# A change to a kernel

A Trainium2 kernel in Tile. Each change is traced through the code before it is run; then its result is given, and at the end why.

## The inputs

From the reference program:

~~~python
kernel_name = 'mk_perceiver_d2_seqx_r2_9e5c8c'
~~~

The reference program's inputs, by name, type and shape:

~~~text
x: float32 [8, 64, 512]
ctx_1024: float32 [8, 1601, 512]
mask_BxS2_bf1: bool [8, 1601]
L0_xattn_Wq: float32 [1024, 512]
L0_xattn_Wkv: float32 [2048, 512]
L0_xattn_Wout: float32 [512, 1024]
L0_xattn_b_out: float32 [512]
L0_attn_q_w: float32 [1024, 512]
L0_attn_k_w: float32 [256, 512]
L0_attn_v_w: float32 [256, 512]
L0_attn_o_w: float32 [512, 1024]
L0_attn_dw_r: float32 [512, 1, 7]
L0_attn_pw_r: float32 [512, 512]
L0_attn_dw_i: float32 [512, 1, 7]
L0_attn_pw_i: float32 [512, 512]
L0_attn_gate_w: float32 [512, 512]
L0_attn_alpha_raw: float32 [1]
L0_ffn_W_proj: float32 [512, 512]
L0_ffn_b_proj: float32 [512]
L0_ffn_W_gate: float32 [512, 8]
L0_ffn_W1: float32 [8, 512, 2048]
L0_ffn_b1: float32 [8, 2048]
L0_ffn_ln1_g: float32 [8, 2048]
L0_ffn_ln1_b: float32 [8, 2048]
L0_ffn_W2: float32 [8, 2048, 512]
L0_ffn_b2: float32 [8, 512]
L0_ffn_ln_g: float32 [512]
L0_ffn_ln_b: float32 [512]
L1_xattn_Wq: float32 [512, 512]
L1_xattn_bq: float32 [512]
L1_xattn_Wk: float32 [512, 512]
L1_xattn_bk: float32 [512]
L1_xattn_Wv: float32 [512, 512]
L1_xattn_bv: float32 [512]
L1_xattn_Wp: float32 [512, 512]
L1_xattn_bp: float32 [512]
L1_xattn_q_gamma: float32 [32]
L1_xattn_q_beta: float32 [32]
L1_xattn_k_gamma: float32 [32]
L1_xattn_k_beta: float32 [32]
L1_attn_Wq: float32 [512, 512]
L1_attn_Wk: float32 [512, 512]
L1_attn_Wv: float32 [512, 512]
L1_attn_u: float32 [16, 32]
L1_attn_v: float32 [16, 32]
L1_attn_Wo: float32 [512, 512]
L1_attn_bo: float32 [512]
L1_ffn_w1: float32 [2048, 512]
L1_ffn_b1: float32 [2048]
L1_ffn_w2: float32 [512, 2048]
L1_ffn_b2: float32 [512]
~~~

## The kernel

This version passes the check below. Parts that the changes do not touch are left out, as marked.

~~~python
import functools
from contextlib import ExitStack
import numpy as np
import concourse.bass as bass
import concourse.tile as tile
from concourse import mybir
from concourse.bass import ds, ts
from concourse.masks import make_identity
F32 = mybir.dt.float32
BF16 = mybir.dt.bfloat16
U8 = mybir.dt.uint8
U32 = mybir.dt.uint32
# ... lines 13 to 15 left out
PSUM = bass.MemoryType.PSUM
DRAM = bass.MemoryType.DRAM
P = 128
B, S, D = 8, 64, 512
NT = B * S // P
DC = D // P
# ... lines 22 to 28 left out
class Ctx:
    def __init__(self, tc, pool):
# ... lines 31 to 33 left out
        self.ident = pool.tile([P, P], F32, tag="ident", name="ident")
# ... lines 35 to 37 left out
    def copy(self, out, in_):
        self.turn += 1
        if self.turn % 2:
            self.nc.vector.tensor_copy(out, in_)
        else:
            self.nc.scalar.copy(out, in_)
# ... lines 44 to 60 left out
    def normalizer(self, pool, x, known=None):
        _, mv, rstd = known or self.statistics(pool, x)
# ... lines 63 to 89 left out
NK = len(KT)
# ... lines 91 to 93 left out
NPAIR = LAST // 2
# ... lines 95 to 102 left out
def l0_xattn(K, x, d, ternary):
    tc, nc = K.tc, K.nc
    with ExitStack() as es:
        wp = es.enter_context(tc.tile_pool(name="a_w", bufs=1))
        cp = es.enter_context(tc.tile_pool(name="a_ctx", bufs=NPAIR))
# ... lines 108 to 121 left out
        zp = es.enter_context(tc.tile_pool(name="a_z", bufs=1))
# ... lines 123 to 171 left out
        def piece(shape, name):
            return zp.tile([P, 1024], F32, tag="piece", name=name, bufs=2).rearrange(
                "p (a b) -> p a b", b=shape[-1]
            )
        REST = (NT - 1) * P
        def columns_of(norm, n):
            xnT = zp.tile([P, DC, REST], F32, tag="xnT", name="xnT")
            for t in range(n):
                xn = zp.tile([P, D], F32, tag="xn", name="xn")
                norm(t, xn)
                ps = ps_m.tile([P, DC, P], F32, tag="mm", name="xt_ps")
                for c in range(DC):
                    nc.tensor.transpose(ps[:, c, :], xn[:, ts(c, P)], K.ident)
                K.copy(xnT[:, :, ts(t, P)], ps)
            return xnT
        def keys_side(pair, c, wk, qT):
            for h in range(2):
                nc.tensor.matmul(
                    pair[h], lhsT=wk[ds(h * H2, H2), ts(c, P)], rhs=qT[ds(h * H2, H2), :], start=True, stop=True
                )
        def keys_side_of_rest(xnT):
            for g in range(NG):
# ... lines 194 to 197 left out
                ps = ps_m.tile([P, HALF], F32, tag="mm", name="q_ps")[:, :REST]
# ... lines 199 to 203 left out
                for c in range(DC):
                    pair = [ps_m.tile([P, HALF], F32, tag="mm", name="qk_ps")[:, :REST] for _ in range(2)]
                    keys_side(pair, c, w[:, 1, :], qT)
                    stage = zp.tile([P, B - 2, 2, S], F32, tag="stage", name="stage", bufs=2)
                    for h in range(2):
                        K.copy(stage[:, :, h, :], pair[h].rearrange("p (b q) -> p b q", q=S))
# ... lines 210 to 215 left out
        def some(n):
            for _ in range(n):
# ... lines 218 to 233 left out
        m8 = wp.tile([B * NK, P], U8, tag="m8", name="m8")
        m32 = wp.tile([B * NK, P], F32, tag="m32", name="m32")
# ... lines 236 to 238 left out
        place = [tp.tile([P, 4, 3, QH], F32, tag="pt", name="stage").rearrange("p a b q -> p (a b q)") for _ in range(2)]
        qk = wp.tile([P, DC, HALF], F32, tag="qk", name="qk")
        qT = piece([NG, P], "qT")
        def keys_side_of_first(j):
            n = j + 1
            for i in range(NG // 2):
                g = j * (NG // 2) + i
                pair = [(ps_m.tile([P, DC, 2, S], F32, tag="mm", name="qk_ps") if j else bank([P, DC, 2, S], "qk_ps")) for _ in range(2)]
                for c in range(DC):
                    keys_side([ps[:, c].rearrange("p b q -> p (b q)") for ps in pair], c, wk[:, g, :], qT[:, g, :])
                k, at = divmod((0, 4)[j] + n * i, 6)
                stage = place[k][:, ds(at * DC * P, n * DC * P)].rearrange("p (b c h q) -> p b c h q", b=n, c=DC, h=2)
                for h in range(2):
                    if j:
                        K.copy(stage[:, :, :, h, :], pair[h].rearrange("p c b q -> p b c q"))
                    else:
                        K.copy(qk[:, :, ds(g * P + h * S, S)], pair[h][:, :, 0, :])
                        K.copy(stage[:, 0, :, h, :], pair[h][:, :, 1, :])
# ... lines 257 to 261 left out
        for j in range(2):
# ... lines 263 to 273 left out
            if j == 0:
                for _ in keys_side_of_first(0):
# ... lines 276 to 279 left out
        ps = ps_m.tile([P, B * NK], F32, tag="mm", name="m_ps")
        nc.tensor.transpose(ps, m32, K.ident[: B * NK, : B * NK])
        nc.vector.tensor_scalar(
            bias.rearrange("p b k -> p (b k)"), ps, 1.0, -MASKED, ALU.subtract, ALU.mult
# ... lines 284 to 289 left out
                ternary.scales(ps_m.tile([P, 16], F32, tag="mm", name="w_ps"), ones[:, 0:1])
# ... lines 291 to 293 left out
        class Run:
            def __init__(self):
                self.before = None
            def add(self, mul, take):
# ... lines 298 to 322 left out
            def fourth(self):
                if self.before:
                    mul, take, x_, _ = self.before
# ... lines 326 to 331 left out
        class Scores:
# ... lines 333 to 335 left out
            def keep(self, out, ps):
                nc.scalar.copy(out, ps)
            p1 = u2 = p5 = keep
            def sum(self, j, n, ps, other):
                nc.vector.scalar_tensor_tensor(
                    self.s[:, self.k + j, ts(n, QH)], ps, self.bias[j], other, ALU.add, ALU.add
# ... lines 342 to 352 left out
        def scores(b, qkt, ctxT):
# ... lines 354 to 356 left out
            right = {
# ... lines 358 to 360 left out
            ps = ps_m.tile([P, HALF], F32, tag="mm", name="s_ps")
# ... lines 362 to 365 left out
            for i in range(NPAIR):
                def mul(ps, n, start, i=i):
                    for e in range(2):
                        nc.tensor.matmul(
                            ps,
                            lhsT=ctxT[i][:, Quarters.LEFT[n], ts(e, P)],
                            rhs=right[n][:, e, :],
# ... lines 373 to 376 left out
                run.add(mul, Scores(s, m, b, i))
# ... lines 378 to 380 left out
        def top_of(m):
            ps = ps_m.tile([P, 4, P], F32, tag="mm", name="m_ps")
            for i in range(4):
                nc.tensor.transpose(ps[:, i, :], m[:, ts(i, P)], K.ident)
            top = tp.tile([P, 4], F32, tag="top", name="top")
            nc.vector.tensor_reduce(top, ps, AX.X, ALU.max)
            ps = ps_m.tile([P, HALF], F32, tag="mm", name="top_ps")
            for i in range(4):
                nc.tensor.matmul(
                    ps[:, ts(i, P)], lhsT=top[:, i : i + 1].to_broadcast([P, P]), rhs=K.ident, start=True, stop=True
                )
            return ps
        def softmax(s, top):
            parts = []
            for k in (LAST, *range(0, LAST, 2)):
                n = min(2, NK - k)
                nc.vector.tensor_sub(s[:, k : k + n], s[:, k : k + n], top.unsqueeze(1).to_broadcast([P, n, HALF]))
# ... lines 398 to 413 left out
        class Mixed:
# ... lines 415 to 418 left out
            def keep(self, out, ps, h, n):
                if self.first:
                    nc.scalar.copy(out, ps)
# ... lines 422 to 427 left out
            def p5(self, out, ps):
                if self.first:
                    w = ps_m.tile([P, HALF], F32, tag="mm", name="w_ps")[:, :QH]
                    self.tail(w, 1, 1, True)
                    nc.scalar.copy(out, w)
# ... lines 433 to 445 left out
            def c21(self, ps):
                if self.first:
                    self.tail(ps, 1, 0, False)
                    nc.scalar.copy(self.of(1, 0), ps)
                else:
                    nc.vector.tensor_add(self.of(1, 0), ps, self.of(1, 0))
        def attend(half, s, soft, ctx, o):
# ... lines 453 to 457 left out
            for part, right in enumerate(parts):
                pairs = range(3 * part, 3 * part + 3)
                for m in range(2):
                    def mul(ps, n, start, m=m, pairs=pairs, right=right):
                        for i, pair in enumerate(pairs):
                            nc.tensor.matmul(
                                ps,
                                lhsT=ctx[pair][:, Quarters.LEFT[n], ts(m, P)],
                                rhs=right[n][:, i, :],
# ... lines 467 to 479 left out
                    run.add(mul, Mixed(a, m, part == 0, tail))
                    some(2 * part)
# ... lines 482 to 484 left out
            sums = ps_m.tile([P, NG // 2, S], F32, tag="mm", name="sum_ps")
            for h in range(2):
                nc.tensor.matmul(sums[ds(h * H2, H2)], lhsT=ones, rhs=total4[:, :, h, :], start=True, stop=True)
            rs = tp.tile([P, NG // 2, S], F32, tag="rs", name="rs", bufs=1)
            nc.vector.reciprocal(rs, sums)
            ps = ps_m.tile([P, NG // 2, S], F32, tag="mm", name="v_ps")
            for g in range(NG // 2):
                for c in range(DC):
                    for h in range(2):
                        nc.tensor.matmul(
                            ps[ds(h * H2, H2), g, :],
                            lhsT=wvT[:, c, ds(g * P + h * H2, H2)],
# ... lines 497 to 501 left out
        def project_out(t, o):
            ps = ps_m.tile([P, D], F32, tag="mm", name="o_ps")
            for k in range(0, NG, 3):
                n = min(3, NG - k)
                w = cp.tile([P, 7, QH], F32, tag="pair", name="wo")[:, :6, :]
# ... lines 507 to 511 left out
                nc.sync.dma_start(w, d["L0x_Wo"][ds(k * P, n * P), :].rearrange("(g p) n -> p g n", p=P))
# ... lines 513 to 515 left out
                        ps, lhsT=o[:, g].rearrange("p b q -> p (b q)"), rhs=w[:, i, :], start=g == 0, stop=g == NG - 1
                    )
            nc.vector.tensor_add(x[:, t, :], x[:, t, :], bo)
            nc.vector.tensor_add(x[:, t, :], x[:, t, :], ps)
        o = tp.tile([P, NG, 2, S], F32, tag="o", name="o", bufs=1)
        before = None
        for step in range(2 * B + 1):
            if step < 2 * B:
                b, half = divmod(step, 2)
                if step:
                    now, ctxT = queries_of(b, half), load_columns(b)
                    if half == 0:
                        nc.sync.dma_start(
                            ctxT_tail[:, :, :TAIL], d["ctxT"][b, :, LAST * P :].rearrange("(c p) n -> p c n", p=P)
                        )
                s, m = scores(b, now, ctxT)
                top = top_of(m)
                if step == 1:
                    between = keys_side_of_rest(columns_of(norm_rest, NT - 1))
            if before:
                b0, half0 = divmod(step - 1, 2)
                attend(half0, *before, load_rows(b0), o[:, :, b0 % 2, :])
                if half0 and b0 + 1 < B:
                    nc.sync.dma_start(ctx_tail[:TAIL], d["ctx"][b0 + 1, LAST * P :, :])
            if step < 2 * B:
                before = s, softmax(s, top)
            aside(step)
            if step == 3:
                some(5 * NG)
            if step and step % 4 == 0:
                project_out(step // 4 - 1, o)
                if step < 2 * B:
                    o = tp.tile([P, NG, 2, S], F32, tag="o", name="o", bufs=1)
NLOW = 4
NHIGH = 29
KS = 7
PADL = NHIGH + KS - 1
def fourier_constants():
    n = np.arange(S)
    f = np.arange(S // 2 + 1)
    ang = 2 * np.pi * ((f[:, None] * n[None, :]) % S) / S
    fwd = np.stack([np.cos(ang), -np.sin(ang)])
    w = np.where((f == 0) | (f == S // 2), 1.0, 2.0)[:, None] / S
# ... lines 559 to 577 stand in the diff
        for part in range(2):
            low[b, :, b, part] = fwd[part, :NLOW].T
            ilow[b, part, :, b] = inv[part, :NLOW]
    group = np.arange(64) // NLOW
# ... lines 582 to 591 stand in the diff
    }
    return {k: v.astype(np.float32) for k, v in f32.items()}
# ... lines 594 to 624 stand in the diff
        xl = bp.tile([64, D], F32, tag="xl", name="xl")
        ps = pm.tile([P, D], F32, tag="mm", name="xl_ps")
# ... lines 627 to 640 stand in the diff
        for g in range(NG):
            for c in range(DC):
                nc.tensor.matmul(
                    ps[:, g, :], lhsT=qw[:, c, ts(g, P)], rhs=xlT[:, c, :], start=c == 0, stop=c == DC - 1
                )
# ... lines 646 to 651 stand in the diff
            for c in range(DC):
                nc.tensor.matmul(
# ... lines 654 to 684 stand in the diff
        pT = bp.tile([P, 4, P], F32, tag="pT", name="pT")
        ps = pm.tile([P, 4, P], F32, tag="mm", name="pT_ps")
# ... lines 687 to 696 stand in the diff
                ps[:64],
                lhsT=pT[:, n // 2, ds(64 * (n % 2), 64)],
                rhs=ow[:, n // 2, n % 2, :],
                start=n == 0,
# ... lines 701 to 708 stand in the diff
                src = xc[:, c, part].rearrange("p t b l -> p (t b) l")
                for j in range(KS):
                    w = dw[:, c, part, j : j + 1]
                    if j == 0:
                        nc.vector.tensor_scalar_mul(y, src[:, :, ds(j, NHIGH)], w)
# ... lines 714 to 756 stand in the diff
    m = pool.tile([P, NG], F32, tag="sm_m", name="sm_m")
    rs = pool.tile([P, NG], F32, tag="sm_rs", name="sm_rs")
    nc.vector.tensor_reduce(m, s, AX.X, ALU.max)
    nc.vector.tensor_sub(s, s, m.unsqueeze(2).to_broadcast(shape))
    nc.scalar.activation(s, s, AF.Exp)
    nc.vector.tensor_reduce(m, s, AX.X, ALU.add)
    nc.vector.reciprocal(rs, m)
    return rs
def pairs_attend(K, pool, psum, s, rs, vs, e, shared):
    nc = K.nc
    pT = pool.tile([64, NG, P], F32, tag="pa_pT", name="pa_pT")
    for g in range(0, NG, 4):
        ps = psum.tile([P, 4, P], F32, tag="mm", name="pa_t")
        for i in range(4):
            nc.tensor.transpose(ps[:64, i, :], s[:, g + i, :], K.ident)
        K.copy(pT[:, ds(g, 4), :], ps[:64])
    o = pool.tile([P, NG, e], F32, tag="pa_o", name="pa_o")
    ps = psum.tile([P, NG, 64], F32, tag="mm", name="pa_ps")
    for g in range(NG):
        nc.tensor.matmul(ps[:, g, :], lhsT=pT[:, g, :], rhs=vs[g], start=True, stop=True)
    own_heads(K, o, ps, rs, e, shared)
    return o
def own_heads(K, o, ps, rs, e, shared=False):
    if shared:
        K.nc.vector.tensor_mul(o, ps, rs.unsqueeze(2).to_broadcast([P, NG, e]))
        return
    for h in range(2):
        r = ds(64 * h, 64)
        K.nc.vector.tensor_mul(
            o[r], ps[r, :, ds(e * h, e)], rs[r].unsqueeze(2).to_broadcast([64, NG, e])
        )
E_ = 8
HID = 2048
CAP = 128
def routing_constants():
    i = np.arange(P)
    return {
        "c_before": (i[:, None] < i[None, :]).astype(np.float32),
        "c_slot": np.broadcast_to(i.astype(np.float32), (P, P)),
        "c_zero": np.zeros((P, D), np.float32),
        "c_order": np.broadcast_to((E_ - np.arange(E_)).astype(np.float32), (P, NT, E_)),
    }
# ... lines 799 to 801 left out
        self.K, self.pool, self.d = K, pool, d
        self.more = None
# ... lines 804 to 827 left out
def l0_ffn(K, x, d, experts, slots, done, ahead):
    tc, nc = K.tc, K.nc
    with ExitStack() as es:
        wp = es.enter_context(tc.tile_pool(name="c_w", bufs=1))
        bp = es.enter_context(tc.tile_pool(name="c_b", bufs=1))
        lp = es.enter_context(tc.tile_pool(name="c_l", bufs=2))
        experts.more = es.enter_context(tc.tile_pool(name="c_m", bufs=experts.MORE))
        ph = es.enter_context(tc.tile_pool(name="c_psh", bufs=4, space=PSUM))
        pt = es.enter_context(tc.tile_pool(name="c_pst", bufs=2, space=PSUM))
        pm = es.enter_context(tc.tile_pool(name="c_psm", bufs=2, space=PSUM))
        def weight(name, shape, src):
            t = wp.tile(shape, F32, tag=name, name=name)
            nc.scalar.dma_start(t, src)
            return t
        wg = experts.wg
        bpj = weight("L0f_bp", [P, D], bcast_rows(d["L0f_bp"]))
        before = weight("c_before", [P, P], d["c_before"])
        slot = weight("c_slot", [P, P], d["c_slot"])
        order = weight("c_order", [P, NT, E_], d["c_order"])
        g1 = weight("L0f_g1", [P, E_, 16], d["L0f_g1"])
        be1 = weight("L0f_be1", [P, E_, 16], d["L0f_be1"])
        lg = weight("L0f_lg", [P, D], bcast_rows(d["L0f_lg"]))
        lb = weight("L0f_lb", [P, D], bcast_rows(d["L0f_lb"]))
        ones = wp.tile([P, P], F32, tag="ones", name="ones")
        nc.gpsimd.memset(ones, 1.0)
        xf = bp.tile([P, NT, D], F32, tag="xf", name="xf")
        key = bp.tile([P, NT], F32, tag="key", name="key")
        index = bp.tile([P, NT], U32, tag="index", name="index")
        with tc.tile_pool(name="c_q", bufs=1) as qp:
            wpj = experts.wpj
            xn = qp.tile([P, NT, D], F32, tag="xn", name="xn")
            xT = qp.tile([P, DC, B * S], F32, tag="xT", name="xT")
            K.layernorm(lp, x, xn)
            K.tokens_to_columns(pt, "t", xn, xT)
            for t in range(NT):
                ps = pm.tile([P, D], F32, tag="mm", name="xf_ps")
# ... lines 864 to 866 left out
            xfT = qp.tile([P, DC, B * S], F32, tag="xT", name="xfT")
            K.tokens_to_columns(pt, "t", xf, xfT)
            logit = qp.tile([P, NT, E_], F32, tag="logit", name="logit")
            ps = pm.tile([P, NT, E_], F32, tag="mm", name="logit_ps")
# ... lines 871 to 877 left out
            wide = top.unsqueeze(2).to_broadcast([P, NT, E_])
            one = qp.tile([P, NT, E_], F32, tag="one", name="one")
            nc.vector.tensor_reduce(top, logit, AX.X, ALU.max)
            nc.vector.tensor_tensor(one, logit, wide, ALU.is_equal)
            nc.vector.tensor_mul(one, one, order)
            nc.vector.tensor_reduce(top, one, AX.X, ALU.max)
            nc.vector.tensor_tensor(one, one, wide, ALU.is_equal)
            ps = pm.tile([P, NT * E_], F32, tag="mm", name="rank_ps")
            earlier = qp.tile([P, NT, E_], F32, tag="earlier", name="earlier")
# ... lines 887 to 894 left out
            nc.vector.tensor_reduce(place_in, rank, AX.X, ALU.add)
            nc.vector.tensor_scalar(top, top, -float(CAP), float(CAP * E_), ALU.mult, ALU.add)
            nc.vector.tensor_add(key, top, place_in)
            nc.vector.tensor_scalar(place_in, place_in, float(CAP), float(2 * CAP * E_), ALU.is_ge, ALU.mult)
# ... lines 899 to 905 left out
        rp = es.enter_context(tc.tile_pool(name="c_r", bufs=2))
        for t in range(NT):
            nc.gpsimd.tensor_add(x[:, t, :], x[:, t, :], lb)
        def gather(e):
            b1 = rp.tile([P, HID], F32, tag="b1", name="b1")
            b2 = rp.tile([P, D], F32, tag="b2", name="b2")
            nc.scalar.dma_start(b1, bcast_rows(d["L0f_b1"][e]))
            nc.scalar.dma_start(b2, bcast_rows(d["L0f_b2"][e]))
            tok = rp.tile([P, DC, CAP], F32, tag="tok", name="tok")
            ps = pm.tile([P, DC, CAP], F32, tag="mm", name="tok_ps")
            rows = rp.tile([P, NT, P], F32, tag="rows", name="rows")
            if e > 1:
                nc.scalar.dma_start(rows, slots[ts(e, CAP), :].rearrange("p (c n) -> p c n", n=P))
                for c in range(DC):
                    nc.tensor.transpose(ps[:, c, :], rows[:, c, :], K.ident)
            else:
                for t in range(NT):
                    nc.vector.tensor_scalar(
                        rows[:, t, :], slot, float(CAP * e), key[:, t : t + 1], ALU.add, ALU.is_equal
# ... lines 925 to 932 left out
        class Hidden:
            def __init__(self, e, got):
                self.e, (self.tok, self.b1, self.b2) = e, got
                self.w1, self.w2 = experts.held.pop(e)
                self.h = rp.tile([P, HID], F32, tag="h", name="h")
                self.st = rp.tile([P, 4, 6], F32, tag="st", name="st")
                self.hT = rp.tile([P, 16, CAP], F32, tag="hT", name="hT")
            def block(self, n):
                h = self.h[:, ts(n, 512)]
                ps = ph.tile([P, 512], F32, tag="h", name="h_ps")
# ... lines 943 to 948 left out
            def norm(self):
                mv = rp.tile([P, 2], F32, tag="mv", name="mv")
                var = rp.tile([P, 1], F32, tag="var", name="var")
                rstd = rp.tile([P, 1], F32, tag="rstd", name="rstd")
                nc.vector.bn_aggr(mv, self.st.rearrange("p n s -> p (n s)"))
                K.rsqrt(rstd, mv[:, 1:2], 1.0, EPS, var)
                nc.vector.tensor_scalar(self.h, self.h, mv[:, 0:1], rstd, ALU.subtract, ALU.mult)
            def turn(self, n):
                ps = pt.tile([P, 4, CAP], F32, tag="t", name="hT_ps")
                for i in range(4):
                    f = 4 * n + i
                    nc.tensor.transpose(ps[:, i, :], self.h[:, ts(f, P)], K.ident)
                    nc.scalar.activation(
                        self.hT[:, f, :], ps[:, i, :], AF.Gelu,
                        bias=be1[:, self.e, f : f + 1], scale=g1[:, self.e, f : f + 1],
                    )
            def out(self):
                ps = pm.tile([P, D], F32, tag="mm", name="oe_ps")
# ... lines 967 to 970 left out
                oe = rp.tile([P, D], F32, tag="oe", name="oe")
# ... lines 972 to 974 left out
        now, after = Hidden(0, gather(0)), gather(1)
# ... lines 976 to 997 left out
        o = bp.tile([P, NT, D], F32, tag="xf", name="o")
# ... lines 999 to 1005 left out
        for t in range(NT):
            _, mv, rstd = K.statistics(lp, o[:, t : t + 1, :], functools.partial(K.root, lp))
            nc.vector.scalar_tensor_tensor(o[:, t, :], o[:, t, :], mv[:, 0, 0:1], lg, ALU.subtract, ALU.mult)
            nc.vector.scalar_tensor_tensor(x[:, t, :], o[:, t, :], rstd[:, 0:1], x[:, t, :], ALU.mult, ALU.add)
DH = 32
def center_weights(K, pool, w, name):
    nc = K.nc
    for c in range(w.shape[1]):
        m = pool.tile([P, 16], F32, tag=name, name=name)
        w3 = w[:, c, :].rearrange("p (h e) -> p h e", e=DH)
        nc.vector.tensor_reduce(m, w3, AX.X, ALU.add)
        nc.vector.tensor_scalar_mul(m, m, 1.0 / DH)
        nc.vector.tensor_sub(w3, w3, m.unsqueeze(2).to_broadcast([P, 16, DH]))
class Ahead:
    def __init__(self, K, d, keys, queries):
        self.K, self.d, self.pool, self.queries = K, d, keys, queries
    def load(self):
        nc, d = self.K.nc, self.d
        def weight(pool, name, shape, src):
            t = pool.tile(shape, F32, tag=name, name=name)
            nc.sync.dma_start(t, src)
            return t
        def chunks(src):
            return src.rearrange("(c p) n -> p c n", p=P)
        self.wk = weight(self.pool, "L1x_WkT", [P, DC, D], chunks(d["L1x_WkT"]))
        self.bk = weight(self.pool, "L1x_bk", [P, DC], d["L1x_bk"])
        self.across = weight(self.pool, "c_center", [P, P], d["c_center"])
        self.wq = weight(self.queries, "L1x_WqT", [P, DC, D], chunks(d["L1x_WqT"]))
        self.bq = weight(self.queries, "L1x_bq", [P, D], bcast_rows(d["L1x_bq"]))
        self.ctxT = [
            weight(self.queries, f"ctxT{i}", [P, DC, n], chunks(d["ctxT"][0, :, k0 : k0 + n])) for i, (k0, n) in enumerate(CK[:2])
        ]
    def center(self):
        for w in self.wk, self.wq, self.bq.unsqueeze(1):
            center_weights(self.K, self.pool, w, "mean")
def scale_heads(K, pool, y):
# ... lines 1042 to 1047 left out
    nc.vector.tensor_reduce(v, sq.rearrange("p (h e) -> p h e", e=DH), AX.X, ALU.add)
    K.root(pool, r, v, 1.0 / DH, EPS, v)
    nc.vector.tensor_mul(y3, y3, r.unsqueeze(2).to_broadcast([P, 16, DH]))
CK = [(0, 384), (384, 384), (768, 384), (1152, NKV - 1152)]
def l1_xattn(K, x, d, ahead, queries_done, in_last):
    tc, nc = K.tc, K.nc
    NK = len(KT)
    with ExitStack() as es:
        ep = es.enter_context(tc.tile_pool(name="d_e", bufs=1))
        cp = es.enter_context(tc.tile_pool(name="d_c", bufs=5))
        qp = es.enter_context(tc.tile_pool(name="d_sq", bufs=4))
        vp = es.enter_context(tc.tile_pool(name="d_v", bufs=1))
        wp = es.enter_context(tc.tile_pool(name="d_w", bufs=1))
        rp = es.enter_context(tc.tile_pool(name="d_r", bufs=3))
        ps_s = es.enter_context(tc.tile_pool(name="d_ps_s", bufs=3, space=PSUM))
        ps_t = es.enter_context(tc.tile_pool(name="d_ps_t", bufs=2, space=PSUM))
        ps_m = es.enter_context(tc.tile_pool(name="d_ps_m", bufs=2, space=PSUM))
        ps_a = es.enter_context(tc.tile_pool(name="d_ps_a", bufs=1, space=PSUM))
        def weight(pool, name, shape, src):
            t = pool.tile(shape, F32, tag=name, name=name)
            nc.sync.dma_start(t, src)
            return t
        def chunked(pool, name):
            return weight(pool, name, [P, DC, D], d[name].rearrange("(c p) n -> p c n", p=P))
        def place():
            return cp.tile([P, DC, CK[-1][1]], F32, tag="ctxT", name="ctxT")
# ... lines 1074 to 1079 left out
        ctxT = [place() for _ in range(4)]
# ... lines 1081 to 1083 left out
        sel = weight(wp, "c_heads", [P, 64], d["c_heads"])
        past = weight(wp, "c_past", [P, 1], d["c_past"])
        wv = chunked(vp, "L1x_WvT")
        ln = weight(wp, "L1x_ln", [P, 4], d["L1x_ln"])
        bv = weight(wp, "L1x_bv", [P, DC], d["L1x_bv"])
        qb = wp.tile([P, DC, B, 2, S], F32, tag="qb", name="qb")
        wo = chunked(wp, "L1x_Wp")
        bo = weight(wp, "L1x_bp", [P, D], bcast_rows(d["L1x_bp"]))
# ... lines 1092 to 1102 left out
        ps = ps_t.tile([P, DC], F32, tag="t", name="bk_ps")
        nc.tensor.matmul(ps, lhsT=ahead.across, rhs=bk, start=True, stop=True)
        nc.vector.tensor_copy(bk, ps)
        def project_keys(ctxT, c, r):
            sums = None
            for i, (k0, n) in enumerate(CK):
                ps = ps_m.tile([P, D], F32, tag="mm", name="k_ps")
# ... lines 1110 to 1114 left out
                nc.scalar.activation(kT[c][:, ds(k0, n)], ps[:, :n], AF.Identity, bias=bk[:, c : c + 1], scale=1.0)
# ... lines 1116 to 1123 left out
        def deviations():
            for sq, g, r in pending:
                n = CK[2 * g + 1][1]
                ps = ps_t.tile([P, D], F32, tag="t", name="sum_ps")
                for j in range(2):
                    m = CK[2 * g + j][1]
                    nc.tensor.matmul(ps[ds(64 * j, 64), :m], lhsT=sel, rhs=sq[j][:, :m], start=True, stop=True)
                rows = last_sums if g else rp.tile([P, 384], F32, tag="sums", name="sums", bufs=2)
                nc.scalar.copy(rows[:, :384], ps[:, :384])
                if n > 384:
                    nc.scalar.copy(rows[64:, 384:n], ps[64:, 384:n])
                tiles = 4 if g else 3
                ps = ps_t.tile([P, 4, 68], F32, tag="t", name="sumT_ps")
                for t in range(tiles):
                    nc.tensor.transpose(ps[:, t, :], rows[:68, ts(t, P)], K.ident[:68, :68])
                for j in range(2):
                    at, n = 3 * (2 * g + j), tiles if j else 3
                    nc.vector.tensor_scalar(
                        r[:, at : at + n, :], ps[:, :n, ds(64 * j, 4)], 1.0 / DH, EPS, ALU.mult, ALU.add
                    )
                at, n = 6 * g, tiles + 3
# ... lines 1145 to 1148 left out
        def new_r():
            return rp.tile([P, NK, 4], F32, tag="r", name="r", bufs=8)
# ... lines 1151 to 1154 left out
        ps = ps_m.tile([P, D], F32, tag="mm", name="bo_ps")
# ... lines 1156 to 1160 left out
        with tc.tile_pool(name="d_q", bufs=1) as tq, tc.tile_pool(name="d_l", bufs=2) as lp:
            wq, bq = ahead.wq, ahead.bq
            xn = tq.tile([P, NT, D], F32, tag="xn", name="xn")
# ... lines 1164 to 1169 left out
                ps = ps_m.tile([P, D], F32, tag="mm", name="q_ps")
# ... lines 1171 to 1192 left out
        def project_values(ctxT, k):
            i = min(k // 3, 3)
            k0, kn = KT[k]
            at = k0 - CK[i][0]
            ps = ps_m.tile([P, D], F32, tag="mm", name="v_ps")
# ... lines 1198 to 1267 left out
            ps = ps_m.tile([P, D], F32, tag="mm", name="out_ps")
# ... lines 1269 to 1328 left out
def positions():
    pos = np.arange(S - 1, -1, -1, dtype=np.float32)
    inv = (1.0 / 10000.0 ** (np.arange(0, DH, 2, dtype=np.float32) / np.float32(DH))).astype(np.float32)
    ang = (pos[:, None] * inv[None, :]).astype(np.float64)
    r = np.concatenate([np.sin(ang), np.cos(ang)], axis=-1).astype(np.float32)
    of = np.arange(P) // DH % 2
# ... lines 1335 to 1338 left out
class TernaryWeights:
    PIECES = 16
    def __init__(self, K, pool, memory, d):
# ... lines 1342 to 1344 left out
        self.part = pool.tile([P, 2, 8], F32, tag="wpart", name="wpart")
# ... lines 1346 to 1400 left out
def l1_tail(K, x, d, w, known):
    tc, nc = K.tc, K.nc
    FIRST = NT - 1
    with ExitStack() as es:
        ep = es.enter_context(tc.tile_pool(name="e_e", bufs=1, reuse_waits="tile"))
        wp = es.enter_context(tc.tile_pool(name="e_w", bufs=1, reuse_waits="tile"))
        rp = es.enter_context(tc.tile_pool(name="e_r", bufs=2))
        dp = es.enter_context(tc.tile_pool(name="e_d", bufs=1, space=DRAM))
        pe = es.enter_context(tc.tile_pool(name="e_pse", bufs=3, space=PSUM))
        pm = es.enter_context(tc.tile_pool(name="e_psm", bufs=3, space=PSUM))
# ... lines 1411 to 1420 left out
        def weight(pool, name, shape, src):
            t = pool.tile(shape, F32, tag=name, name=name)
            nc.sync.dma_start(t, src)
            return t
        def chunked(t, name):
            t = t.rearrange("p (c n) -> p c n", n=D)
            nc.sync.dma_start(t, d[name].rearrange("(c p) n -> p c n", p=P))
            return t
# ... lines 1429 to 1436 left out
        class Group:
# ... lines 1438 to 1441 left out
            def turn(self):
                for i, t in enumerate(self.tiles):
                    xn = ep.tile([P, D], F32, tag="xn", name="xn")
# ... lines 1445 to 1534 left out
                ps = psum.tile([P, D], F32, tag=tag, name="v_ps")
# ... lines 1536 to 1541 left out
        def probabilities(t):
# ... lines 1543 to 1549 left out
            wide = m.unsqueeze(2).to_broadcast([P, 16, S])
# ... lines 1551 to 1560 left out
                ps = pm.tile([P, D], F32, tag="mm", name="pT_ps")
# ... lines 1562 to 1565 left out
        def attend(t, pT):
            o = [
                pm.tile([P, D], F32, tag="mm", name="o_ps").rearrange("p (c h q) -> p c h q", c=DC, h=2)
# ... lines 1569 to 1589 left out
            ps = pm.tile([P, D], F32, tag="mm", name="out_ps")
# ... lines 1591 to 1650 left out
            ps = pm.tile([P, D], F32, tag="mm", name="o2_ps")
# ... lines 1652 to 1682 left out
def program(tc, d):
    nc = tc.nc
    with tc.tile_pool(name="const", bufs=1) as cp, tc.tile_pool(name="memory", bufs=1, space=DRAM) as memory:
        K = Ctx(tc, cp)
# ... lines 1687 to 1691 left out
        with tc.tile_pool(name="experts", bufs=4) as ep:
# ... lines 1693 to 1701 left out
            ahead = Ahead(
                K, d,
                keys.enter_context(tc.tile_pool(name="keys", bufs=1, side="right")),
                queries.enter_context(tc.tile_pool(name="queries", bufs=1, side="right")),
# ... lines 1706 to 1708 left out
        with tc.tile_pool(name="early", bufs=NT - 1) as sp:
# ... lines 1710 to 1717 left out
def layout(i):
    wkv = i["L0_xattn_Wkv"]
    kw = i["L0_attn_k_w"].reshape(4, 1, 64, D)
    dw = np.stack([i["L0_attn_dw_r"][:, 0], i["L0_attn_dw_i"][:, 0]], 1)
# ... lines 1722 to 1796 left out
~~~

## The check

Each version is built for the chip and then run in the instruction-level simulator with its race detector on. The run must end, and the outputs must be finite and agree with the reference within bounds. A version can fail by a data race, a semaphore race, a deadlock, NaN or inf, wrong values, a read of memory that it has not written, or a refusal by the build. The simulator fills memory that was never written with NaN and refuses most reads of bytes that still belong to an earlier tile. Tile gives a tile its slot at its first write; tiles of one tag take their slots in the order in which the code first writes them, while other ready work may be reordered; a deadlock over slots is found when the kernel is built.

## Change 1, to the kernel above

~~~diff
--- before.py
+++ after.py
@@ -559,19 +559,17 @@
     inv = np.stack([w * np.cos(ang), -w * np.sin(ang)])
     inv[1, 0] = inv[1, S // 2] = 0.0
     conv = np.zeros((2, S, 2, 2, PADL))
-    high = np.zeros((2, S, 2, 64))
-    ihigh = np.zeros((2, 64, 2, S))
-    mean = np.zeros((2, S, 2))
-    spread = np.zeros((NT, 2, NT, 2, 64))
+    ihigh = np.zeros((2, 2, 64, 2, S))
+    mix = np.zeros((2, S, 2, S))
+    spread = np.zeros((NT, 2, NT, 64))
     for b in range(2):
         at = slice(b * NHIGH, (b + 1) * NHIGH)
         for part in range(2):
             conv[b, :, part, b, KS - 1 :] = fwd[part, NLOW:].T
-            high[b, :, part, at] = fwd[part, NLOW:].T
-            ihigh[part, at, b, :] = inv[part, NLOW:]
-            for t in range(NT):
-                spread[t, b, t, part, at] = 1.0
-        mean[b, :, b] = 1.0 / S
+            ihigh[:, part, at, b, :] = inv[part, NLOW:]
+            mix[b, :, b, :] += fwd[part, NLOW:].T @ inv[part, NLOW:]
+        for t in range(NT):
+            spread[t, b, t, at] = 1.0
     low = np.zeros((B, S, B, 2, NLOW))
     ilow = np.zeros((B, 2, NLOW, B, S))
     for b in range(B):
@@ -582,10 +580,9 @@
     apart = np.where(group[:, None] == group[None, :], 0.0, -FMAX)
     f32 = {
         "c_conv": conv.reshape(P, 4 * PADL),
-        "c_high": high.reshape(P, P),
-        "c_ihigh": ihigh.reshape(P, P),
-        "c_mean": mean.reshape(P, 2),
-        "c_spread": spread.reshape(B, NT * P),
+        "c_mix": mix.reshape(P, P),
+        "c_ihigh": ihigh.transpose(0, 2, 1, 3, 4).reshape(P, 2 * P),
+        "c_spread": spread.reshape(B, NT * 64),
         "c_low": low.reshape(NT, P, 64),
         "c_ilow": ilow.reshape(64, B * S),
         "c_apart": np.concatenate([apart, apart]),
@@ -594,31 +591,35 @@
 def l0_attn(K, x, d, after_loads):
     tc, nc = K.tc, K.nc
     with ExitStack() as es:
-        wp = es.enter_context(tc.tile_pool(name="b_w", bufs=1))
-        bp = es.enter_context(tc.tile_pool(name="b_b", bufs=1))
-        rp = es.enter_context(tc.tile_pool(name="b_r", bufs=2))
-        pm = es.enter_context(tc.tile_pool(name="b_ps", bufs=6, space=PSUM))
-        def weight(name, shape, src):
-            t = wp.tile(shape, F32, tag=name, name=name)
+        cp = es.enter_context(tc.tile_pool(name="b_c", bufs=1, side="right", reuse_waits="tile"))
+        wp = es.enter_context(tc.tile_pool(name="b_w", bufs=1, reuse_waits="tile"))
+        bp = es.enter_context(tc.tile_pool(name="b_b", bufs=1, reuse_waits="tile"))
+        rp = es.enter_context(tc.tile_pool(name="b_r", bufs=2, reuse_waits="tile"))
+        pm = es.enter_context(tc.tile_pool(name="b_ps", bufs=4, space=PSUM))
+        ph = es.enter_context(tc.tile_pool(name="b_psh", bufs=4, space=PSUM))
+        def weight(pool, name, shape, src):
+            t = pool.tile(shape, F32, tag=name, name=name)
             nc.sync.dma_start(t, src)
             return t
         def const(name):
             a = d[name]
-            return weight(name, list(a.shape), a)
+            return weight(cp, name, list(a.shape), a)
         def chunked(name):
             a = d[name]
-            return weight(name, [P, DC, a.shape[1]], a.rearrange("(c p) n -> p c n", p=P))
-        low = weight("c_low", [P, NT, 64], d["c_low"].rearrange("t p n -> p t n"))
-        conv, high, mean, spread = const("c_conv"), const("c_high"), const("c_mean"), const("c_spread")
-        dw = weight("L0a_dw", [P, DC, 2, KS], d["L0a_dw"])
+            return weight(wp, name, [P, DC, a.shape[1]], a.rearrange("(c p) n -> p c n", p=P))
+        low = weight(cp, "c_low", [P, NT, 64], d["c_low"].rearrange("t p n -> p t n"))
+        conv = const("c_conv")
+        dw = weight(cp, "L0a_dw", [P, DC, 2, KS], d["L0a_dw"])
         qw, kw, vw = chunked("L0a_qwT"), chunked("L0a_kwT"), chunked("L0a_vwT")
-        apart, ilow, ihigh = const("c_apart"), const("c_ilow"), const("c_ihigh")
+        apart, spread = const("c_apart"), const("c_spread")
+        gw = chunked("L0a_gwT")
+        alpha = cp.tile([64, 2], F32, tag="alpha", name="alpha")
+        raw = cp.tile([64, 1], F32, tag="alpha_raw", name="alpha_raw")
+        nc.sync.dma_start(raw, d["L0a_alpha"].unsqueeze(0).partition_broadcast(64))
+        ow = weight(wp, "L0a_ow", [P, 4, 2, D], d["L0a_ow"].rearrange("c h p n -> p c h n"))
         pw = [chunked("L0a_pwrT"), chunked("L0a_pwiT")]
-        gw = chunked("L0a_gwT")
-        ow = weight("L0a_ow", [P, 4, 2, D], d["L0a_ow"].rearrange("c h p n -> p c h n"))
-        alpha = wp.tile([64, 2], F32, tag="alpha", name="alpha")
-        raw = wp.tile([64, 1], F32, tag="alpha_raw", name="alpha_raw")
-        nc.sync.dma_start(raw, d["L0a_alpha"].unsqueeze(0).partition_broadcast(64))
+        mix, ilow = const("c_mix"), const("c_ilow")
+        ihigh = weight(cp, "c_ihigh", [P, 2, P], d["c_ihigh"].rearrange("p (r n) -> p r n", r=2))
         after_loads()
         xn = bp.tile([P, NT, D], F32, tag="xn", name="xn")
         K.layernorm(rp, x, xn)
@@ -627,14 +628,31 @@
         for t in range(NT):
             nc.tensor.matmul(ps[:64], lhsT=low[:, t, :], rhs=xn[:, t, :], start=t == 0, stop=t == NT - 1)
         nc.vector.tensor_copy(xl, ps[:64])
+        wide = [P, DC * 2 * NT * 2 * PADL]
+        xc = bp.tile(wide, F32, tag="xc", name="xc").rearrange(
+            "p (c r t b l) -> p c r t b l", c=DC, r=2, t=NT, b=2
+        )
+        def channels(c):
+            for t in range(NT):
+                ps = pm.tile([P, 2, 2, 2, PADL], F32, tag="mm", name="xc_ps")
+                for i in range(2):
+                    nc.tensor.matmul(
+                        ps[:, i].rearrange("p r b l -> p (r b l)"),
+                        lhsT=xn[:, t, ts(c + i, P)],
+                        rhs=conv,
+                        start=True,
+                        stop=True,
+                    )
+                for i in range(2):
+                    K.copy(xc[:, c + i, :, t], ps[:, i])
+        channels(0)
         xlT = bp.tile([P, DC, 64], F32, tag="xlT", name="xlT")
         ps = pm.tile([P, DC, 64], F32, tag="mm", name="xlT_ps")
         for c in range(DC):
-            for t in range(NT):
-                nc.tensor.matmul(
-                    ps[:, c, :], lhsT=xn[:, t, ts(c, P)], rhs=low[:, t, :], start=t == 0, stop=t == NT - 1
-                )
+            nc.tensor.transpose(ps[:, c, :], xl[:, ts(c, P)], K.ident[:64, :64])
         nc.vector.tensor_copy(xlT, ps)
+        mT = bp.tile([P, DC, B], F32, tag="mT", name="mT")
+        nc.vector.tensor_scalar_mul(mT, xlT.rearrange("p c (b k) -> p c b k", b=B)[:, :, :, 0], 1.0 / S)
         qb = bp.tile([P, NG, P], F32, tag="qb", name="qb")
         nc.gpsimd.memset(qb, 0.0)
         ps = pm.tile([P, NG, 64], F32, tag="mm", name="q_ps")
@@ -646,6 +664,7 @@
         for h in range(2):
             r = ds(64 * h, 64)
             nc.scalar.mul(qb[r, :, ds(64 * h, 64)], ps[r], 64**-0.5)
+        channels(2)
         kT = bp.tile([P, 4, 64], F32, tag="kT", name="kT")
         ps = pm.tile([P, 4, 64], F32, tag="mm", name="k_ps")
         for g in range(4):
@@ -654,31 +673,26 @@
                     ps[:, g, :], lhsT=kw[:, c, ts(g, P)], rhs=xlT[:, c, :], start=c == 0, stop=c == DC - 1
                 )
         nc.vector.tensor_copy(kT, ps)
-        v = bp.tile([64, 256], F32, tag="v", name="v")
-        ps = pm.tile([P, 256], F32, tag="mm", name="v_ps")
-        for c in range(DC):
-            nc.tensor.matmul(ps[:64], lhsT=xlT[:, c, :], rhs=vw[:, c, :], start=c == 0, stop=c == DC - 1)
-        nc.vector.tensor_copy(v, ps[:64])
-        xc = bp.tile([P, DC, 2, NT, 2, PADL], F32, tag="xc", name="xc")
-        for t in range(NT):
-            for c in range(0, DC, 2):
-                ps = pm.tile([P, 2, 2, 2, PADL], F32, tag="mm", name="xc_ps")
-                for i in range(2):
-                    nc.tensor.matmul(
-                        ps[:, i].rearrange("p r b l -> p (r b l)"),
-                        lhsT=xn[:, t, ts(c + i, P)],
-                        rhs=conv,
-                        start=True,
-                        stop=True,
-                    )
-                for i in range(2):
-                    K.copy(xc[:, c + i, :, t], ps[:, i])
         s = bp.tile([P, NG, 64], F32, tag="s", name="s")
         ps = pm.tile([P, NG, 64], F32, tag="mm", name="s_ps")
         for g in range(NG):
             nc.tensor.matmul(ps[:, g, :], lhsT=qb[:, g, :], rhs=kT[:, g // 2, :], start=True, stop=True)
         nc.vector.tensor_add(s, ps, apart.unsqueeze(1).to_broadcast([P, NG, 64]))
         rs = softmax_rows(K, rp, s)
+        v = bp.tile([64, 256], F32, tag="v", name="v")
+        ps = pm.tile([P, 256], F32, tag="mm", name="v_ps")
+        for c in range(DC):
+            nc.tensor.matmul(ps[:64], lhsT=xlT[:, c, :], rhs=vw[:, c, :], start=c == 0, stop=c == DC - 1)
+        nc.vector.tensor_copy(v, ps[:64])
+        gates = bp.tile([B, D], F32, tag="gates", name="gates")
+        ps = pm.tile([P, D], F32, tag="mm", name="g_ps")
+        for c in range(DC):
+            nc.tensor.matmul(ps[:B], lhsT=mT[:, c, :], rhs=gw[:, c, :], start=c == 0, stop=c == DC - 1)
+        nc.scalar.activation(gates, ps[:B], AF.Sigmoid)
+        nc.scalar.activation(alpha[:, 0:1], raw, AF.Sigmoid)
+        nc.vector.tensor_scalar(alpha[:, 1:2], alpha[:, 0:1], -1.0, 1.0, ALU.mult, ALU.add)
+        fused = bp.tile([64, D], F32, tag="fused", name="fused")
+        nc.vector.tensor_scalar_mul(fused, xl, alpha[:, 1:2])
         p = pairs_attend(
             K, bp, pm, s, rs, [v[:, ds(64 * (g // 2), 64)] for g in range(NG)], 64, shared=True
         )
@@ -687,10 +701,6 @@
         for i in range(4):
             nc.tensor.transpose(ps[:, i, :], p[:, ts(i, 2), :].rearrange("p g e -> p (g e)"), K.ident)
         nc.vector.tensor_copy(pT, ps)
-        nc.scalar.activation(alpha[:, 0:1], raw, AF.Sigmoid)
-        nc.vector.tensor_scalar(alpha[:, 1:2], alpha[:, 0:1], -1.0, 1.0, ALU.mult, ALU.add)
-        fused = bp.tile([64, D], F32, tag="fused", name="fused")
-        nc.vector.tensor_scalar_mul(fused, xl, alpha[:, 1:2])
         ps = pm.tile([P, D], F32, tag="mm", name="a_ps")
         for n in range(8):
             nc.tensor.matmul(
@@ -701,8 +711,9 @@
                 stop=n == 7,
             )
         nc.vector.scalar_tensor_tensor(fused, ps[:64], alpha[:, 0:1], fused, ALU.mult, ALU.add)
-        z = bp.tile([P, DC, NT, 2, 64], F32, tag="z", name="z")
-        nc.gpsimd.memset(z, 0.0)
+        z = bp.tile([P, DC, 2, NT, 64], F32, tag="z", name="z")
+        nc.gpsimd.memset(z.rearrange("p c r t n -> p (c r t) n")[:, :, 2 * NHIGH :], 0.0)
+        hs = [[ph.tile([P, D], F32, tag="h", name="h_ps") for _ in range(2)] for _ in range(2)]
         for c in range(DC):
             for part in range(2):
                 y = rp.tile([P, B, NHIGH], F32, tag="y", name="y")
@@ -714,43 +725,37 @@
                     else:
                         nc.vector.scalar_tensor_tensor(y, src[:, :, ds(j, NHIGH)], w, y, ALU.mult, ALU.add)
                 nc.scalar.activation(
-                    z[:, c, :, part, : 2 * NHIGH], y.rearrange("p (t b) l -> p t (b l)", b=2), AF.Gelu
+                    z[:, c, part, :, : 2 * NHIGH], y.rearrange("p (t b) l -> p t (b l)", b=2), AF.Gelu
                 )
-        mT = bp.tile([P, DC, B], F32, tag="mT", name="mT")
-        ps = pm.tile([P, DC, B], F32, tag="mm", name="mT_ps")
-        for c in range(DC):
-            for t in range(NT):
-                nc.tensor.matmul(ps[:, c, ts(t, 2)], lhsT=xn[:, t, ts(c, P)], rhs=mean, start=True, stop=True)
-        nc.vector.tensor_copy(mT, ps)
-        gates = bp.tile([B, D], F32, tag="gates", name="gates")
-        ps = pm.tile([P, D], F32, tag="mm", name="g_ps")
-        for c in range(DC):
-            nc.tensor.matmul(ps[:B], lhsT=mT[:, c, :], rhs=gw[:, c, :], start=c == 0, stop=c == DC - 1)
-        nc.scalar.activation(gates, ps[:B], AF.Sigmoid)
-        for t in range(NT):
-            gate = rp.tile([P, D], F32, tag="gate", name="gate")
-            ps = pm.tile([P, D], F32, tag="mm", name="gate_ps")
-            nc.tensor.matmul(ps, lhsT=spread[:, ts(t, P)], rhs=gates, start=True, stop=True)
-            nc.scalar.copy(gate, ps)
-            ps = pm.tile([P, D], F32, tag="mm", name="h_ps")
-            for part in range(2):
-                for c in range(DC):
+                for u in range(2):
                     nc.tensor.matmul(
-                        ps[ds(64 * part, 64)],
-                        lhsT=z[:, c, t, part, :],
+                        hs[u][part],
+                        lhsT=z[:, c, part, ts(u, 2), :].rearrange("p t n -> p (t n)"),
                         rhs=pw[part][:, c, :],
                         start=c == 0,
                         stop=c == DC - 1,
                     )
-            a = rp.tile([P, D], F32, tag="a", name="a")
-            nc.vector.tensor_mul(a, ps, gate)
-            ps = pm.tile([P, D], F32, tag="mm", name="xh_ps")
-            nc.tensor.matmul(ps, lhsT=high, rhs=xn[:, t, :], start=True, stop=True)
-            nc.vector.tensor_add(a, ps, a)
-            ps = pm.tile([P, D], F32, tag="mm", name="y_ps")
-            nc.tensor.matmul(ps, lhsT=ilow[:, ts(t, P)], rhs=fused, start=True, stop=False)
-            nc.tensor.matmul(ps, lhsT=ihigh, rhs=a, start=False, stop=True)
-            nc.vector.tensor_add(x[:, t, :], x[:, t, :], ps)
+        a = bp.tile(wide, F32, tag="xc", name="a")[:, : 4 * D].rearrange("p (u r n) -> p u r n", u=2, r=2)
+        for u in range(2):
+            gate = rp.tile([P, D], F32, tag="gate", name="gate")
+            ps = pm.tile([P, D], F32, tag="mm", name="gate_ps")
+            nc.tensor.matmul(ps, lhsT=spread[:, ts(u, P)], rhs=gates, start=True, stop=True)
+            nc.scalar.copy(gate, ps)
+            for part in range(2):
+                nc.vector.tensor_mul(a[:, u, part, :], hs[u][part], gate)
+            ys = [pm.tile([P, D], F32, tag="mm", name="y_ps") for _ in range(2)]
+            for i in range(2):
+                nc.tensor.matmul(ys[i], lhsT=ilow[:, ts(2 * u + i, P)], rhs=fused, start=True, stop=False)
+            for i in range(2):
+                nc.tensor.matmul(ys[i], lhsT=mix, rhs=xn[:, 2 * u + i, :], start=False, stop=False)
+            for part in range(2):
+                for i in range(2):
+                    r = ds(64 * i, 64)
+                    nc.tensor.matmul(
+                        ys[i], lhsT=ihigh[r, part, :], rhs=a[r, u, part, :], start=False, stop=part == 1
+                    )
+            for i in range(2):
+                nc.vector.tensor_add(x[:, 2 * u + i, :], x[:, 2 * u + i, :], ys[i])
 def softmax_rows(K, pool, s):
     nc = K.nc
     shape = list(s.shape)
~~~

### Trace

1. Hunks in order.
- Constants: `high`, `mean` removed; `mix` added; `ihigh` gains a copy axis; `spread` loses `part`.
- Dict: `c_mix` [128,128], `c_ihigh` [128,256], `c_spread` [8,256].
- Pools: new `cp` (right side), `reuse_waits="tile"`; PSUM `pm` 4 + `ph` 4; loads reordered.
- `channels`, `xc` as flat `wide` tile; `xlT` by transpose; `mT` from `xlT`.
- `channels(2)` after `qb`; `v`, `gates`, `alpha`, `fused` moved.
- `z` re-laid, partial memset; `hs` accumulates inside the conv loop.
- Tail over `u`: `a` under tag "xc", `ys` groups with `mix` and `ihigh[r]`.

2. Sizes. NT=4, DC=4, PADL=35, NHIGH=29, so 2·NHIGH=58. `q_ps` is [P,NG,64] and `ow` has 8 pieces, giving NG=8, 512 fp32. PSUM: `pm` 4 banks + `ph` 4 = 8, the full count. Is another PSUM pool alive? `program` shows only `const`, `memory`, `experts` pools; `l0_ffn` and `l1_xattn` each open 8 banks of their own, so nothing outer holds one. Eight fits.

3. Algebra. Old result: ilow·fused + Σ_part ihigh_part·(gate·h_part + high_part·xn). The last term is Σ_part inv.T·fwd·xn. `mix[b,:,b,:] += fwd[part,NLOW:].T @ inv[part,NLOW:]` is [s_in,s_out], and lhsT=`mix` contracts s_in. Correct. `ihigh[:, part, at, b, :] = inv[part, NLOW:]`: target (2,29,64), source (29,64) broadcasts. Transposed to (copy,row,part,b,s): partition = 64·copy+row, free = part×128. The `r=2` rearrange matches.

4. `mT`. `xl` rows are (b,part,k) = 8·2·4 = 64. `rearrange("p c (b k)", b=B)` gives k=8, index 0 = part 0, frequency 0, where `fwd[0,0]` = cos 0 = 1: the sum over the sequence. Times 1/S is the mean for batch b. Old order `ts(t,2)` gave batch 2t+b, the same. `xlT_ps`: input `xl[:, ts(c,P)]` [64,128], identity [64,64], output [128,64]; four transposes in one bank, none accumulates. `xl` is written by `tensor_copy(xl, ps[:64])` beforehand.

5. `xc`. `wide` = 4·2·4·2·35 = 2240 fp32, 8960 B. `channels(0)` writes c=0,1 for t=0..3, `channels(2)` writes c=2,3. `ps[:, i]` is 140 columns, tile 280, one bank. All 2240 are written before the conv reads `xc[:, c, part]`; `(t b)` merge at strides 70 and 35.

6. `z`. Now [c,part,t,64]. Memset covers columns 58..63 of all 32 rows; Gelu writes 0..57 of `z[:, c, part, :, :58]`. The matmul reads `z[:, c, part, ts(u,2), :]`, 128 contiguous columns, all written. Output partition = 64·i+n for t=2u+i. Padding rows give h=0.

7. `hs`. Four tiles tag "h", bufs 4, a bank each. Trip c=0,part=0: `hs[0][0]`, `hs[1][0]` start. part=1: the other two start. c=3 stops each. Groups interleave but in separate banks, so no `start` clears another's bits. No slot is reused.

8. `spread`. Rows (t,b)=batch, columns (t',64). `ts(u,P)` takes t'=2u,2u+1, so gate partition 64·i+n is batch 2t+b's gate for n in `at`, else zero. Aligned with `hs`.

9. `a` under tag "xc", bufs 1. First write `tensor_mul(a[:, 0, 0, :], ...)` needs `xc` released. Readers of `xc` are the vector conv ops, all ahead of it, and `hs[0][0]` itself depends on c=3. The c=3,part=1 conv does not depend on `a`, so no cycle forms. 4·D = 2048 ≤ 2240. Reads `a[r,u,part,:]` follow the full-128-partition write of that slice.

10. `pm` slots, 4 of tag "mm". Before the tail at most one or two tiles are live: each is evacuated by its copy. `a_ps` is read into `fused` before the tail. u=0: `gate_ps`, `ys[0]`, `ys[1]`; u=1 needs three more, the fourth slot plus those released by `scalar.copy(gate, ps)` and `tensor_add(x, x, ys[i])` of u=0, neither of which waits on u=1. `gate` has bufs 2 for two trips. No slot deadlock.

11. SBUF. Added: `xc` unchanged, `z` 8 KiB unchanged, `mix` replaces `high`, `ihigh` +512 B, `spread` −1 KiB, `rp` loses `a` (4 KiB). Net smaller. Whether the right side has room for `cp` (about 6 KiB) depends on left-out lines of `program`; `experts` and `after_loads` sizes are also left out.

12. PE stream for u=0: ilow→ys0 (start), ilow→ys1 (start), mix→ys0, mix→ys1, then ihigh (part0,i0)→ys0, (part0,i1)→ys1, (part1,i0)→ys0, (part1,i1)→ys1. Row positions: `ilow` and `fused` are 64 partitions from 0, a 64-row tile at row 0. `mix` is 128 rows. `ihigh[r]`, `a[r]` both start at 64·i, so operands agree in start partition: i=0 row tile 0, i=1 row tile 64.

13. Do two row tiles write one bank unordered? The Trainium skill, page "PSUM — Partial Sum Buffer", states that different row tiles cannot access one bank at once, and measured a collision for two row tiles of one tiling mode. ys0 sees row 0 (K=64), full (K=128), row 0, row 0: a single 64-row tile. ys1 sees ilow at rows 0..63, mix at full rows, then ihigh at rows 64..127 twice. So ys1 receives writes from both 64-row tiles: ilow→ys1 and ihigh(part0,i1)→ys1.

14. What lies between those two? In program order: mix→ys0, mix→ys1, ihigh(0,0)→ys0. Accumulation dependence keeps mix→ys1 after ilow→ys1 and before ihigh→ys1 in the queue whatever else is reordered. The Trainium skill, page "TensorE: Matmul & The Clock Gate", says matmuls start and end in program order, and concurrency is among distinct row groups. mix→ys1 occupies rows 0..127, overlapping ilow's rows 0..63, so it streams after ilow; ihigh at rows 64..127 overlaps mix's rows and streams after it. The chain separates the two 64-row tiles. The adjacent concurrent pair, i=0 and i=1, goes to different banks. Data dependence adds to it: ihigh waits on the vector write of `a`. The full-row mix matmul closes the suspicion on the hardware rule; how the detector treats a full-row matmul between tiles, the Trainium skill does not say.

15. Written-bits. Each `ys[i]` starts once with ilow, M=128, all four quadrants, 512 columns; later matmuls add; `stop` on part 1. Removed blocks (`mT_ps`, `xh_ps`, old `a`) carried no manual waits. `tensor_mul(a, hs, gate)` has one PSUM input; `tensor_add(x, x, ys)` one.

16. Moved reads. `gates` needs `mT`, `gw`, both written above; `fused` needs `alpha[:,1:2]`, written the line before; `raw` loaded earlier. `v` precedes `pairs_attend`. The semantics of `reuse_waits="tile"` are not described; its use concerns reuse of earlier pools' bytes, and for the xc→a slot step 9 shows every `xc` reader on VectorE ahead of the VectorE writer.

17. Weighing. Algebra, initialisation, slots and banks close. The riskiest new access is `ihigh[r]`/`a[r]` at row 64 into `ys[1]`, closed by the `lhsT=mix` matmul standing between the two row tiles; a reported bank conflict there is the leading alternative, then space for `cp`. The version is expected to pass.

Verdict before the run: it passes the check (chance of passing: 66 in 100).

### Result

The version failed with a data race.

~~~text
PsumBankConflict: PSUM bank conflict (core 0): PE WRITE(y_ps_9539) and the earlier PE WRITE(y_ps_9539) both use PSUM bank 1, partitions 0-31, and nothing orders them: the earlier instruction is PE instruction #3929 and engine PE is only synchronized with PE instructions through #3927. PSUM collision: two Tensor Engine matmuls from different row tiles (stationary operands at SBUF partitions 0 and 64, tiling mode 64x128) write the same PSUM bank quadrant (partitions 0-127 and 0-127) without ordering. The PE array runs different row tiles of one tiling mode concurrently; on trn2 this is NRT error 1004 (PSUM_COLLISION) at 4 or more fp32 columns per matmul and silently wrong sums at 1-2 columns.
Prior Instruction I-9541 :  PE Matmult out=[dt.float32@y_ps_9539_set:[[512, 128], [1, 512]]] in=[dt.float32@fused_9394_set:[[512, 64], [1, 512]], dt.float32@c_ilow_9181_set+128:[[512, 64], [1, 128]]] start_tensor_calc=True stop_tensor_calc=False tile_size=(64, 128) tile_position=(0, 0) 
Current Instruction I-9545 :  PE Matmult out=[dt.float32@y_ps_9539_set:[[512, 128], [1, 512]]] in=[dt.float32@a_9531_set+143360:[[2240, 64], [1, 512]], dt.float32@c_ihigh_9183_set+16384:[[256, 64], [1, 128]]] start_tensor_calc=False stop_tensor_calc=False tile_size=(64, 128) tile_position=(64, 0)  update:S[PE_49]+=6
~~~

## Trying a fix

The message names two writes of `y_ps_9539`, bank 1, in tiling mode 64x128: the earlier, I-9541, reads `fused` and `c_ilow` at +128 from partition 0; the current one, I-9545, reads `a` at +143360, which is 64 rows of 2240, from partition 64. They are the `ilow` and the part 0 `ihigh[r]` matmuls of `ys[1]` at u=0. Step 13 named the pair, but step 14 trusted the `mix` matmul between them; PE is synchronized only through #3927 and I-9541 is #3929, so that matmul orders nothing. The new `r = ds(64 * i, 64)` set it off, and u=1 has it too. A repair must leave one 64-row tile per bank. Padding `c_ilow` and `fused` with zeros to 128 rows does so for all four `ys` tiles and keeps the paired `ihigh` tiles.

~~~diff
--- before.py
+++ after.py
@@ -585,5 +585,5 @@
         "c_spread": spread.reshape(B, NT * 64),
         "c_low": low.reshape(NT, P, 64),
-        "c_ilow": ilow.reshape(64, B * S),
+        "c_ilow": np.concatenate([ilow.reshape(64, B * S), np.zeros((64, B * S))]),
         "c_apart": np.concatenate([apart, apart]),
     }
@@ -692,6 +692,7 @@
         nc.scalar.activation(alpha[:, 0:1], raw, AF.Sigmoid)
         nc.vector.tensor_scalar(alpha[:, 1:2], alpha[:, 0:1], -1.0, 1.0, ALU.mult, ALU.add)
-        fused = bp.tile([64, D], F32, tag="fused", name="fused")
-        nc.vector.tensor_scalar_mul(fused, xl, alpha[:, 1:2])
+        fused = bp.tile([P, D], F32, tag="fused", name="fused")
+        nc.gpsimd.memset(fused[64:], 0.0)
+        nc.vector.tensor_scalar_mul(fused[:64], xl, alpha[:, 1:2])
         p = pairs_attend(
             K, bp, pm, s, rs, [v[:, ds(64 * (g // 2), 64)] for g in range(NG)], 64, shared=True
@@ -711,5 +712,5 @@
                 stop=n == 7,
             )
-        nc.vector.scalar_tensor_tensor(fused, ps[:64], alpha[:, 0:1], fused, ALU.mult, ALU.add)
+        nc.vector.scalar_tensor_tensor(fused[:64], ps[:64], alpha[:, 0:1], fused[:64], ALU.mult, ALU.add)
         z = bp.tile([P, DC, 2, NT, 64], F32, tag="z", name="z")
         nc.gpsimd.memset(z.rearrange("p c r t n -> p (c r t) n")[:, :, 2 * NHIGH :], 0.0)
~~~

`ys[0]` then sees full-row matmuls and row tile 0, `ys[1]` full-row matmuls and row tile 64, so neither tile meets two row tiles of one mode. The added rows are zero in both operands, so sums stay, and the bytes per partition do not grow. The risk is that a full-row write followed by the tile at 64 is also refused, though the message limits the hazard to one tiling mode. A later fault may still be hidden. Chance of passing: 82 in 100.

The patched version passed the check.

The run confirms that `ilow` over 128 rows clears the report at both `u`, with 128-row matmuls followed by the tile at row 64 accepted; it was not run on a chip. "That matmul orders nothing" holds for the check's count of synchronized instructions; the message does not show what the `mix` matmul does on a chip. The patch cures the fault and keeps the paired `ihigh` tiles; the cost is 64 zero rows in `c_ilow` and one memset. "A repair must leave one 64-row tile per bank" is too strong: synchronization between the two tiles would also serve.

## Why change 1 failed

The rule that decides the case is in the message and in the Trainium skill, page "PSUM — Partial Sum Buffer": two row tiles of one tiling mode may not write one bank at once, and software must synchronize them. In the original kernel, `ilow` at row 0 shared `y_ps` only with a 128-row `ihigh`, so no second row tile was present.

Overlapping writes would raise error 1004 on a chip. Whether the intervening 128-row `mix` matmul prevents the overlap there was not run.

The trace in hindsight. Step 13 named the exact pair, and step 14 dismissed it: "The full-row mix matmul closes the suspicion on the hardware rule". It assumed that a 128-row matmul queued between two row tiles is enough to order their writes. The TensorE page reports that matmuls start and end in program order, and the PSUM page that their writes land in issue order, yet the PSUM page still leaves row tiles that share a bank to software. The step admitted that the detector's treatment was unknown, yet step 17 counted the risk as closed.

"Data dependence adds to it" was also false. `ihigh` does wait on the vector write of `a`, but `tensor_mul(a[:, u, part, :], hs[u][part], gate)` depends on `hs` and `gate_ps`, whose matmuls both precede the `ilow` matmuls, so that wait does not cover the `ilow` write. No printed line puts another engine's dependence between the two writes. The patched version adds none either: it removes the second row tile from the bank.

Step 11's sizes hold: `spread` shrinks from 8×512 to 8×256, `z` is 8 KiB, `rp` loses the two 2 KiB slots of `a`, and `cp` sums to about 6.5 KiB. Step 2 has a slip: the printed lines of `program` also open `keys`, `queries` and `early`, not only the three pools it lists. None of these is opened as a PSUM pool, so the result is not affected.

To carry over. When a change splits an accumulation into matmuls of fewer than 128 rows, list the operand start partition of every matmul into each PSUM tile. Two different row tiles of one tiling mode writing the same quadrant of one bank need real synchronization, and queue order or a full-row matmul between them should not be counted as that.
